# A change to a kernel

A Trainium2 kernel in raw Bass. Each change is traced through the code before it is run; then its result is given, and at the end why.

## The inputs

From the reference program:

~~~python
kernel_name = 'mk_gnn_preln_d2_gnn_r8_1e8d78'
~~~

The reference program's inputs, by name, type and shape:

~~~text
x: float32 [3750, 256]
src: int32 [120000]
dst: int32 [120000]
edge_type_8: int32 [120000]
L0_gnn_conv_weights: float32 [8, 4, 256, 64]
L0_gnn_attn_l: float32 [8, 4, 64]
L0_gnn_attn_r: float32 [8, 4, 64]
L0_gnn_h_bias: float32 [256]
L1_gnn_basis: float32 [4, 256, 256]
L1_gnn_comp: float32 [8, 4]
L1_gnn_loop_w: float32 [256, 256]
L1_gnn_h_bias: float32 [256]
L1_gnn_ln_gamma: float32 [256]
L1_gnn_ln_beta: float32 [256]
~~~

## The kernel

This version passes the check below. Parts that the changes do not touch are left out, as marked.

~~~python
from contextlib import ExitStack
import concourse.bass as bass
import numpy as np
from concourse import mybir
N, E, D, NREL, NH, HD = 3750, 120000, 256, 8, 4, 64
NB = 30
TAIL = N - (NB - 1) * 128
PAIRS = (E + NB * 255) // 256
CH = 2 * PAIRS
G = 32
GROUPS = [(k, min(G, CH - k)) for k in range(0, CH, G)]
KT = -(-CH // 128)
ER, EC = 125, 960
EP = E + 128
ROW0 = D + NH
FAR = 1048576.0
NEG = -1e30
CUT = 1e31
BIG = float(2.0**100)
F32, I32, BF16, FR = mybir.dt.float32, mybir.dt.int32, mybir.dt.bfloat16, mybir.dt.float32r
UPPER = -4096
ALU = mybir.AluOpType
ACT = mybir.ActivationFunctionType
AX = mybir.AxisListType.X
VE, TE = mybir.EngineType.DVE, mybir.EngineType.PE
class Queue:
    def __init__(self, sem, lag=0):
        self.items, self.sem, self.n, self.lag = [], sem, 0, lag
    def __call__(self, fn, *waits):
        if self.lag and self.n >= self.lag:
            waits = (*waits, (self.sem, self.n + 1 - self.lag))
        self.n += 1
        self.items.append((fn, waits, (self.sem, 1)))
        return (self.sem, self.n)
    def quiet(self, fn, *waits):
        self.items.append((fn, waits, None))
    def dma(self, stream, fn, *waits):
        stream[1] += 16
        self.items.append((fn, waits, (stream[0], 16)))
        return (stream[0], stream[1])
    def last(self):
        return (self.sem, self.n)
    def play(self, eng):
        seen = {}
        for fn, waits, inc in self.items:
            for w in waits:
                if w is not None and seen.get(w[0].num, 0) < w[1]:
                    eng.wait_ge(w[0], w[1])
                    seen[w[0].num] = w[1]
            ins = fn(eng)
            if inc is not None:
                ins.then_inc(inc[0], inc[1])
def program(nc, x, src, dst, et, w0, al, ar, hb0, basis, comp, loopw, hb1, gam, bet, out):
    tab0 = nc.dram_tensor("tab0", [NB * 128 * NREL, ROW0], F32).ap()
    tab1 = nc.dram_tensor("tab1", [NB * 128 * NREL, D], F32).ap()
    w1d = nc.dram_tensor("w1d", [128, 18 * 256], F32).ap()
    sdst = nc.dram_tensor("sdst", [EP, 1], F32).ap()
    skey = nc.dram_tensor("skey", [EP, 1], F32).ap()
    okey = nc.dram_tensor("okey", [E], F32).ap()
    place = nc.dram_tensor("place", [N, 1], F32).ap()
    dlt = nc.dram_tensor("dlt", [KT * 128, 128], BF16).ap()
    rtot = nc.dram_tensor("rtot", [ER], F32).ap()
    ctx = ExitStack()
    with ctx:
        def sb(name, shape, dt=F32):
            return ctx.enter_context(nc.sbuf_tensor(name, shape, dt))
        def sem(name):
            return ctx.enter_context(nc.semaphore(name))
        def stream(name):
            return [sem(name), 0]
        def over(name, shape, dt, at):
            return nc.alloc_sbuf_tensor_at(name, shape, dt, offset=at)[tuple(slice(None) for _ in shape)]
        X = sb("X", [128, NB, D])
        acc_at = nc.sbuf_base
        ACC = sb("ACC", [128, NB * ROW0])
        z_at = nc.sbuf_base
        Z = sb("Z", [128, 2 * G * ROW0])
        FE = Z[:, :].rearrange("p (s k f) -> p s k f", s=2, f=ROW0)
        ST = Z[:, 0:2 * NREL * ROW0].rearrange("p (s r f) -> p s r f", s=2, f=ROW0)
        z0 = 2 * NREL * ROW0
        W0 = Z[:, z0:z0 + 4096].rearrange("p (c n) -> p c n", c=2)
        BAS = Z[:, z0 + 4096:z0 + 6144].rearrange("p (c b o) -> p c b o", c=2, b=4)
        PRD = Z[:, z0 + 6144:z0 + 8192]
        OHZ = sb("OHZ", [128, 2 * G * 128])
        OH = OHZ[:, :].rearrange("p (s k d) -> p s k d", s=2, d=128)
        W1 = OHZ[:, 0:4608].rearrange("p (c n) -> p c n", c=2)
        DLB = OHZ[:, G * 128:].bitcast(BF16).rearrange("p (s k e) -> p s k e", s=2, e=128)
        ALR = (OHZ[:, 4800:6848], Z[:, z0 + 4096:z0 + 6144])
        DN, SN, TN, KN, JN = (OHZ[0:ER, EC * i:EC * (i + 1)] for i in range(5))
        TK = OHZ[:, 4800:5824].rearrange("p (t e) -> p t e", e=128)
        TL = OHZ[:, 5824:6848].rearrange("p (t e) -> p t e", e=128)
        H = OHZ[:, 6848:7360].rearrange("p (s f) -> p s f", s=2)
        HT = OHZ[:, 7360:7872].rearrange("p (s f) -> p s f", s=2)
        ER3 = sb("ER3", [128, 3, NB * 32], BF16)
        idb = sb("idb", [128, 128], BF16)
        DL = sb("DL", [128, KT * 128], BF16)
        KI = sb("KI", [128, KT * 128], I32)
        TD = sb("TD", [128, KT, 128])
        iob = sb("iob", [128, 128])
        ident = sb("ident", [128, 128])
        sel = sb("sel", [128, 4, 128])
        ones = sb("ones", [128, 128])
        k9, n9 = GROUPS[-1]
        sel9 = sb("sel9", [128, 4 * n9])
        rows = sb("rows", [128, 4, D])
        cmp_ = sb("cmp", [128, 32])
        wel = sb("wel", [128, 2, 64])
        weh = sb("weh", [128, 2, 64], FR)
        wex = sb("wex", [128, 2, 64], FR)
        WH = (over("wh0", [128, 2, 2048], FR, acc_at), over("wh1", [128, 2, 2304], FR, z_at + 4 * z0))
        WX = (over("wx0", [128, 2, 2048], FR, z_at + 4 * z0 + 32768), over("wx1", [128, 2, 2304], FR, z_at + 4 * z0 + 18432))
        HX = (over("hx0", [128, 2, 2, 256], FR, acc_at + 16384), over("hx1", [128, 2, 2, 256], FR, z_at + 4 * z0 + 36864))
        HM = [t[:, a:a + 512].rearrange("p (s f) -> p s f", s=2) for t, a in ((ACC, 5120), (OHZ, 5632))]
        MT = (ACC[:, 5632:7680], OHZ[:, 4608:5632])
# ... lines 115 to 124 left out
        kid = sb("kid", [128, KT])
# ... lines 126 to 141 left out
        b32 = sb("b32", [KT, 64], I32)
        ki7 = sb("ki7", [128, G], I32)
        TH = sb("TH", [128, G, NREL])
        ERM = sb("ERM", [128, G, 32])
        TLB = ERM[:, 0:16, :].rearrange("p k r -> p (k r)").bitcast(BF16).rearrange("p (t e) -> p t e", e=128)
        ERS = sb("ERS", [128, G * 4])
        EV = sb("EV", [128, G * 4])
        E2 = sb("E2", [128, G * 4])
        DTS = sb("DTS", [128, 128])
        QQ = sb("QQ", [128, 129])
        FW = sb("FW", [128, 128])
        BW = sb("BW", [128, 128])
        MX = sb("MX", [128, 128])
        ZR = sb("ZR", [128, 128])
        EX = sb("EX", [128, 128])
        PK = sb("PK", [128, 4])
        RV = sb("RV", [1, 4, 128])
        cont = sb("cont", [1, 128])
        sing = sb("sing", [1, 128])
        MK = sb("MK", [1, 4, 128])
        sf = sb("sf", [1, 128])
        tb = sb("tb", [1, 128])
        CF = sb("CF", [1, 2, 128])
        CC = sb("CC", [128, 2])
        g4 = sb("g4", [1, 8, 4])
        gdl = sb("gdl", [1, 4])
        sp4 = sb("sp4", [1, 4])
        F4 = sb("F4", [128, 4])
        nxi = sb("nxi", [ER, 1], I32)
        nxt = sb("nxt", [ER, 1])
        vio = sb("vio", [1, 1])
        flag = sb("flag", [1, 1], I32)
        qi = TH[0:ER, :, :].rearrange("p k r -> p (k r)").bitcast(I32).rearrange("p (a q) -> p a q", a=2)
        qf_ = ERM[0:ER, 0:16, :].rearrange("p k r -> p (k r)").rearrange("p (a q) -> p a q", a=4)
# ... lines 176 to 178 left out
        PB = [ctx.enter_context(nc.psum_tensor(f"PB{i}", [128, 512], F32)) for i in range(8)]
        V, S, P = (Queue(sem(f"s_{n}"), lag=2) for n in ("dve", "act", "pool"))
        T, Y = (Queue(sem(f"s_{n}")) for n in ("pe", "sp"))
        d_e, d_w, d_m = (stream(f"d_{n}") for n in ("edges", "weights", "misc"))
        d_a, d_b = stream("d_attn"), stream("d_basis")
        d_x = [stream(f"d_x{i}") for i in range(4)]
        d_key, d_dst, d_off, d_w1 = (stream(f"d_{n}") for n in ("key", "dst", "off", "w1"))
        d_dlt = stream("d_dlt")
        d_dlb = [stream("d_dlb0"), stream("d_dlb1")]
        d_tab = [stream("d_tab0"), stream("d_tab1")]
        d_fe = [stream("d_fe0"), stream("d_fe1")]
        d_out = stream("d_out")
        def v(fn, *w):
            return V(fn, V.last(), *w)
        zx = V(lambda e: e.memset(X[:, NB - 1, :], 0.0))
        zn = V(lambda e: e.memset(nxi[:, :], 1 << 20))
        full = (NB - 1) * 128
        got_x = {}
        def load_x(i, a, b):
            t = Y.dma(d_x[i], lambda e: e.dma_start(X[:, a:b, :], x[a * 128:b * 128, :].rearrange("(b p) f -> p b f", p=128)))
            got_x.update({k: t for k in range(a, b)})
# ... lines 200 to 211 left out
        for a, t in enumerate((al, ar)):
            got_a = S.dma(d_a, lambda e, a=a, t=t: e.dma_start(
                ALR[a], t.rearrange("(o r) h d -> o (r h d)", o=1).to_broadcast([128, 2048])))
        S.dma(d_m, lambda e: e.dma_start(
            cmp_[:, :], comp.rearrange("(o r) b -> o (r b)", o=1).to_broadcast([128, 32])))
        for i, t in enumerate((hb0, hb1, gam, bet)):
            got_m = S.dma(d_m, lambda e, i=i, t=t: e.dma_start(
                rows[:, i, :], t.rearrange("(o n) -> o n", o=1).to_broadcast([128, D])))
        P(lambda e: e.memset(ident[:, :], 0.0))
        P(lambda e: e.memset(sel[:, :, :], 0.0))
        P(lambda e: e.memset(ones[:, :], 1.0))
        P(lambda e: e.memset(zer[:, :], 0.0))
        P(lambda e: e.memset(QQ[:, :], 0.0))
        P(lambda e: e.memset(gdl[:, :], -1.0))
        P(lambda e: e.memset(sp4[:, :], 0.0))
        P(lambda e: e.memset(cnp[:, :], 0.0))
        P(lambda e: e.iota(iob[:, :], [[1, 128]], base=0, channel_multiplier=0,
                           allow_small_or_imprecise_dtypes=True))
        P(lambda e: e.iota(io30[:, :], [[1, NB]], base=0, channel_multiplier=0,
                           allow_small_or_imprecise_dtypes=True))
        c1 = P(lambda e: e.iota(kid[:, :], [[128, KT]], base=0, channel_multiplier=1,
                                allow_small_or_imprecise_dtypes=True))
        P(lambda e: e.affine_select(out=ident[:, :], in_=ident[:, :], compare_op=ALU.not_equal, fill=1.0,
                                    base=0, pattern=[[-1, 128]], channel_multiplier=1), c1)
        consts = P(lambda e: e.affine_select(
            out=sel[:, :, :].rearrange("p q (h k) -> p q h k", k=32),
            in_=sel[:, :, :].rearrange("p q (h k) -> p q h k", k=32), compare_op=ALU.not_equal, fill=1.0,
            base=0, pattern=[[-32, 4], [0, 4], [-1, 32]], channel_multiplier=1), c1)
        V(lambda e: e.tensor_copy(idb[:, :], ident[:, :]), consts)
        V(lambda e: e.tensor_copy(
            sel9[:, :].rearrange("p (h k) -> p h k", h=4),
            sel[:, (k9 // 32) % 4, :].rearrange("p (h k) -> p h k", k=32)[:, :, 0:n9]), consts)
        def norm_scale(a, b):
            v(lambda e: e.tensor_scalar(ve[:, a:b], mv[:, a:b, 1], 1e-5, None, ALU.add))
            t = S(lambda e: e.activation(sd[:, a:b], ve[:, a:b], ACT.Sqrt), V.last())
            V(lambda e: e.reciprocal(rs[:, a:b], sd[:, a:b]), t)
            return v(lambda e: e.scalar_tensor_tensor(nmr[:, a:b], mv[:, a:b, 0], -1.0, rs[:, a:b], ALU.mult, ALU.mult))
        def split(raw, hi, rest, tmp, *waits):
            m = V(lambda e: e.tensor_scalar(tmp.bitcast(I32), raw.bitcast(I32), UPPER, None, ALU.bitwise_and), V.last(), *waits)
            a = S(lambda e: e.activation(hi, tmp, ACT.Copy), m)
            return a, v(lambda e: e.tensor_tensor(rest, raw, tmp, ALU.subtract))
        def fold():
            done = [None, None]
            for i in range(8):
                a, c, u = i // 4, i // 2 % 2, i % 2
                n, o = slice(1024 * u, 1024 * u + 1024), 32 * a + 16 * u
                m = P(lambda e, n=n, a=a, c=c: e.tensor_tensor(PRD[:, n], W0[:, c, n], ALR[a][:, n], ALU.mult),
                      got_w, got_a, done[u])
                done[u] = V(lambda e, n=n, c=c, o=o: e.tensor_reduce(
                    wel[:, c, o:o + 16], PRD[:, n].rearrange("p (n d) -> p n d", d=HD), AX, ALU.add), m)
            return done[1]
        w0_split = {}
        def flat(t):
            return t.rearrange("p c n -> p (c n)")
        norm0 = {}
        def first_norm(k):
            if k in norm0:
                return norm0[k]
            a = k
            b = min(i for i in (6, 14, NB) if i > a)
            for k in range(a, b):
                V(lambda e, k=k: e.bn_stats(st6[:, k, :], X[:, k, :]), got_x[k])
                v(lambda e, k=k: e.bn_aggr(mv[:, k, :], st6[:, k, :]))
            t = norm_scale(a, b)
            norm0.update({k: t for k in range(a, b)})
            return t
# ... lines 278 to 293 left out
        def sort_if_needed(e):
# ... lines 295 to 297 left out
            def hold(s, to):
                e.wait_ge(s, to)
                e.sem_inc(q_1, 1)
            def chain(s, base):
                done = [0]
                def link(ins):
                    ins.then_inc(s, 1)
                    done[0] += 1
                    hold(s, base + done[0])
                return link, done
            def total(link, to):
                w = 64
                while w:
                    link(e.tensor_tensor(tree[:, 0:w], tree[:, 0:w], tree[:, w:2 * w], ALU.add))
                    w //= 2
                link(e.tensor_copy(to, tree[:, 0:1]))
            def piece(i, second):
# ... lines 315 to 320 left out
                hold(q_l[second], (i + 1) * (48 if second else 32))
                e.indirect_dma_start(cnt, None, place, bass.IndirectOffsetOnAxis(ap=di, axis=0)).then_inc(q_g[second], 16)
                link(e.tensor_copy(dcf, di))
                link(e.tensor_copy(drf[:, 0:ER], dr))
# ... lines 325 to 346 left out
            with e.If(e.value_load(flag[0:1, 0:1], min_val=0, max_val=E) > 0):
# ... lines 348 to 367 left out
                e.wait_ge(q_0, 48)
                e.dma_start(eq[:, 0:ER], rtot.rearrange("(o q) -> o q", o=1).to_broadcast([ER, ER])).then_inc(q_0, 16)
                e.wait_ge(q_0, 64)
                link(e.memset(tree, 0.0))
# ... lines 372 to 379 left out
        state = {}
        def edge_steps():
# ... lines 382 to 384 left out
            Y.dma(d_key, lambda e: e.dma_start(okey.rearrange("(p c) -> p c", c=EC), KN), k)
            Y.dma(d_dst, lambda e: e.dma_start(sdst[0:E, 0].rearrange("(p c) -> p c", c=EC), JN), f)
            yield
            pad = V(lambda e: e.memset(SN[0:1, 0:128], 0.0), k)
            pad2 = V(lambda e: e.memset(SN[0:1, 128:256], FAR), k)
            stored_k = Y.dma(d_key, lambda e: e.dma_start(skey[E:EP, 0].rearrange("(p c) -> p c", p=1), SN[0:1, 0:128]), pad)
            stored_d = Y.dma(d_dst, lambda e: e.dma_start(sdst[E:EP, 0].rearrange("(p c) -> p c", p=1), SN[0:1, 128:256]), pad2)
            V(lambda e: e.tensor_copy(stt[:, 0:1], zer[:, 0:1]), consts)
            for b in range(1, NB):
                v(lambda e, b=b: e.tensor_scalar(TN, JN, 128.0 * b, 0.0, ALU.is_lt, ALU.add,
                                                 accum_out=cnp[0:ER, b:b + 1]), f)
                if b % 2 == 0:
                    yield
            v(lambda e: e.tensor_copy(nxt[:, :], nxi[:, :]))
            v(lambda e: e.scalar_tensor_tensor(TN[:, 0:EC - 1], JN[:, 0:EC - 1], 0.0, JN[:, 1:EC], ALU.add, ALU.is_gt,
# ... lines 400 to 417 left out
            def over(t):
                return t[:, :].unsqueeze(1).to_broadcast([128, KT, NB])
# ... lines 420 to 443 left out
            for _ in range(4):
                yield
            loc = V(lambda e: e.tensor_tensor(TL[:, :, :], TD[:, :, :],
                                              lo[:, :].unsqueeze(2).to_broadcast([128, KT, 128]), ALU.subtract), got)
            cl = v(lambda e: e.tensor_copy(TLB[:, :, :], TL[:, :, :]))
            state["dlt"] = Y.dma(d_dlt, lambda e: e.dma_start(dlt.rearrange("(t p) e -> p t e", p=128), TLB[:, :, :]), cl)
            for t in range(KT):
                m1 = T(lambda e, t=t: e.transpose(PB[5][:, 256:384], TL[:, t, :], ident[:, :]), loc, state["free5"])
                m2 = T(lambda e, t=t: e.transpose(PB[5][:, 384:512], TK[:, t, :], ident[:, :]), got, state["free5"])
                V(lambda e, t=t: e.tensor_copy(DL[:, 128 * t:128 * t + 128], PB[5][:, 256:384]), m1, m2)
                state["free5"] = V(lambda e, t=t: e.tensor_copy(KI[:, 128 * t:128 * t + 128], PB[5][:, 384:512]), m2)
                yield
            state["edges"] = V.last()
        def w1_steps():
            for c in range(2):
                for r in range(NREL):
                    o = PRD[:, 256 * r:256 * r + 256]
                    P(lambda e, c=c, r=r, o=o: e.tensor_scalar(o, BAS[:, c, 0, :], cmp_[:, 4 * r:4 * r + 1], None, ALU.mult),
                      got_m, got_b, got_wel, state.get("w1"))
                    for b in range(1, 4):
                        P(lambda e, c=c, b=b, r=r: e.tensor_scalar(
                            MT[0][:, 512:768], BAS[:, c, b, :], cmp_[:, 4 * r + b:4 * r + b + 1], None, ALU.mult),
                          P.last(), *w0_split[3, 1], *split_e)
                        last = P(lambda e, o=o: e.tensor_tensor(o, o, MT[0][:, 512:768], ALU.add), P.last())
                    yield
                state["w1"] = Y.dma(d_w1, lambda e, c=c: e.dma_start(w1d[:, 2304 * c:2304 * c + 2048], PRD), last)
# ... lines 470 to 472 left out
        def table(layer, got_wts, norm, side=()):
# ... lines 474 to 478 left out
            def relu(b):
                s = b % 2
                hh[b] = S(lambda e: e.activation(H[:, s, :], X[:, b, :], ACT.Relu, bias=nmr[:, b:b + 1],
                                                 scale=rs[:, b:b + 1]),
                          norm(b), tr.get(b - 2), done.get(b - 2))
            def head(b):
# ... lines 485 to 493 left out
                cp[b] = v(lambda e: e.tensor_tensor(hx[:, 1, s, :], t, hm[:, s, :], ALU.subtract),
                          free.get(("mm", b - 2)))
            def product(b, o, n, parts, *waits):
                s, last = b % 2, None
                for i in range(2):
                    for c in range(2):
                        for u in range(2 - i):
                            last = T(lambda e, i=i, c=c, u=u: e.matmul(
                                o, hx[:, i, s, 128 * c:128 * c + 128], parts[u](c),
                                start=(i == 0 and c == 0 and u == 0), stop=(i == 1 and c == 1)),
                                hi[b], cp[b], *waits)
                return last
            def rows_of(b, j):
                s = b % 2
                m = product(b, PB[j][:, :], 512, [lambda c, w=w: w[:, c, 512 * j:512 * j + 512] for w in (wh, wx)],
                            *got_wts[j, 0], *got_wts[j, 1], free.get((j, b - 1)))
                o, i = ST[:, s, 2 * j:2 * j + 2, 0:D], PB[j][:, :].rearrange("p (r f) -> p r f", r=2)
                if j < 2:
                    free[(j, b)] = V(lambda e: e.tensor_copy(o, i), m, stored.get(b - 2))
                else:
                    free[(j, b)] = S(lambda e: e.activation(o, i, ACT.Copy), m, stored.get(b - 2))
# ... lines 515 to 555 left out
            for g in side:
                for _ in g:
                    pass
            return [stored[NB - 2], stored[NB - 1]], T.last(), S.last()
        state["free5"] = None
        w0_split.update({(4, c): split_e for c in range(2)})
        stored, pe_done, act_done = table(0, w0_split, first_norm, [edge_steps(), w1_steps()])
        ready0 = [*stored, pe_done, act_done, state["w1"], state["edges"], state["dlt"], V.last(), (d_key[0], d_key[1]), (d_dst[0], d_dst[1])]
        NG = len(GROUPS)
        summed = {}
        def fetch(g, tab, width, *waits):
            k0, n = GROUPS[g]
            for k in range(n):
                at = bass.IndirectOffsetOnAxis(ap=KI[:, k0 + k:k0 + k + 1], axis=0)
                t = P.dma(d_fe[g % 2], lambda e, k=k, at=at: e.indirect_dma_start(
                    FE[:, g % 2, k, 0:width], None, tab, at), summed.get((g - 2, k // 8)), *waits)
            return t
        places, banks, bank_free, pend = {}, (6, 7, 1), [None, None, None], []
        turn = 0
        def load_places(g):
            k0, n = GROUPS[g]
            top = (NB - 1) * ROW0
            def load(e):
                two = nc.values_load_multi_w_load_instructions(
                    b260[k0 // 128:k0 // 128 + 1, k0 % 128 // 4:(k0 % 128 + n) // 4], engines=[VE],
                    min_val=0, max_val=top << 16 | top)[1]
                places[g] = [nc.s_assert_within(e.snap(h), 0, top, skip_runtime_bounds_check_because=
                                                "a half is the offset of one of NB blocks")
                             for t in two for h in (t & 65535, t >> 16)]
            V.quiet(load)
        def flush():
            while pend:
                pend.pop(0)[1]()
        def pairs(g, first, end, width, slot, ready):
            nonlocal turn
            for q in range(first, end):
# ... lines 592 to 602 left out
                def add(q=q, p=p, m=m, j=j):
                    def go(e):
                        a = ACC[:, bass.ds(places[g][q], width)]
                        return e.tensor_tensor(a, a, p, ALU.add)
                    bank_free[j] = v(go, m)
# ... lines 608 to 611 left out
        row_free, et_free, cf_free = None, None, None
        def load_targets(g, *waits):
            k0, n = GROUPS[g]
            dlb[g] = Y.dma(d_dlb[g % 2], lambda e: e.dma_start(
                DLB[:, g % 2, 0:n, :].rearrange("p k e -> p (k e)"),
                dlt[k0:k0 + n, :].rearrange("(o k) e -> o (k e)", o=1).to_broadcast([128, n * 128])), *waits)
        def turned(g):
            n = GROUPS[g][1]
            d = DLB[:, g % 2, 0:n, :].rearrange("p k e -> p (k e)")
            oht[g] = V(lambda e: e.tensor_scalar(d, d, kid[:, 0:1], None, ALU.is_equal), dlb[g])
        lanes = {}
        def load_lanes(g):
            k0, n = GROUPS[g]
            T.quiet(lambda e: lanes.update({g: nc.values_load_multi_w_load_instructions(
                b32[k0 // 128:k0 // 128 + 1, k0 % 128 // 2:(k0 % 128 + n) // 2], engines=[TE],
                min_val=0, max_val=(NB - 1) * 32)[1]}))
        def target_scores(g):
            n = GROUPS[g][1]
            for q in range(n // 2):
                for k in (2 * q, 2 * q + 1):
                    for i in range(3):
                        m = T(lambda e, q=q, k=k, i=i: e.matmul(
                            PB[2 + k // 16][:, 32 * (k % 16):32 * (k % 16) + 32], DLB[:, g % 2, k, :],
                            ER3[:, i, bass.ds(lanes[g][q], 32)], start=(i == 0), stop=(i == 2)), oht[g], ps_er)
                er_done[g, q // 8] = m
                yield
# ... lines 638 to 649 left out
        def types(g):
            nonlocal ps_er
            k0, n = GROUPS[g]
            V(lambda e: e.tensor_scalar(ki7[:, 0:n], KI[:, k0:k0 + n], 7, None, ALU.bitwise_and), V.last())
            v(lambda e: e.tensor_tensor(TH[:, 0:n, :], ki7[:, 0:n].unsqueeze(2).to_broadcast([128, n, NREL]),
                                        iob[:, 0:NREL].unsqueeze(1).to_broadcast([128, n, NREL]), ALU.is_equal))
            for c in range(0, n, 16):
                w = min(16, n - c)
                ps_er = v(lambda e, c=c, w=w: e.tensor_tensor(
                    ERM[:, c:c + w, :].rearrange("p k (r h) -> p (k r) h", h=4),
                    PB[2 + c // 16][:, 0:32 * w].rearrange("p (a h) -> p a h", h=4),
                    TH[:, c:c + w, :].rearrange("p k r -> p (k r)").unsqueeze(2).to_broadcast([128, w * NREL, 4]),
                    ALU.mult), er_done[g, c // 16])
            v(lambda e: e.tensor_reduce(ERS[:, 0:4 * n].rearrange("p (k h) -> p k h", h=4),
                                        ERM[:, 0:n, :].rearrange("p k (r h) -> p k h r", h=4), AX, ALU.add))
        def head_rows(n):
            return (lambda t: t.rearrange("p (h k) -> p h k", h=4),
                    lambda t: t.rearrange("p (h k) -> p h k", h=4)[:, :, 0],
                    lambda t: t.rearrange("p (h k) -> p h k", h=4)[:, :, n - 1])
        c0, cgv, g0, m0, fz, fe, fm, s0 = (g4[:, i, :] for i in range(8))
        def targets(g):
            nonlocal et_free, row_free
            k0, n = GROUPS[g]
            R = 4 * n
            hk, first, final = head_rows(n)
            sl = sel[:, (k0 // 32) % 4, :] if n == G else sel9[:, :]
            d = T(lambda e: e.matmul(PB[4][0:R, 128:256], sl, TD[:, k0 // 128, :], start=True, stop=True), et_free)
            et_free = V(lambda e: e.tensor_scalar(DTS[0:R, :], PB[4][0:R, 128:256], BIG, None, ALU.mult), d, V.last())
            v(lambda e: e.tensor_tensor(QQ[0:R, 1:128], DTS[0:R, 0:127], DTS[0:R, 1:128], ALU.subtract))
            pk = V(lambda e: e.tensor_copy(PK[0:R, 2:4], DTS[0:R, 0:128:127]))
            for i in (2, 3):
                t = T(lambda e, i=i: e.transpose(PB[5][0:1, 128 * i:128 * i + R], PK[0:R, i:i + 1], ident[0:R, 0:R]),
                      pk, row_free)
            yield
            row_free = V(lambda e: e.tensor_copy(
                RV[:, 2:4, 0:R], PB[5][0:1, 256:512].rearrange("p (a r) -> p a r", r=128)[:, :, 0:R]), t)
            df, dl, co, si = RV[:, 2, 0:R], RV[:, 3, 0:R], cont[:, 0:R], sing[:, 0:R]
            ga, gb, mf, mb = (MK[:, i, 0:R] for i in range(4))
            v(lambda e: e.tensor_tensor(hk(co)[:, :, 1:n], hk(df)[:, :, 1:n], hk(dl)[:, :, 0:n - 1], ALU.is_equal))
            V(lambda e: e.tensor_tensor(first(co), first(df), gdl[:, :], ALU.is_equal))
            V(lambda e: e.tensor_tensor(si, df, dl, ALU.is_equal))
            V(lambda e: e.memset(final(gb), -CUT))
            yield
            v(lambda e: e.tensor_copy(gdl[:, :], final(dl)))
            V(lambda e: e.tensor_tensor(ga, co, si, ALU.mult))
            V(lambda e: e.tensor_tensor(hk(gb)[:, :, 0:n - 1], hk(si)[:, :, 0:n - 1], hk(co)[:, :, 1:n], ALU.mult))
            V(lambda e: e.tensor_scalar(ga, ga, 1.0, CUT, ALU.subtract, ALU.mult))
            V(lambda e: e.tensor_scalar(hk(gb)[:, :, 0:n - 1], hk(gb)[:, :, 0:n - 1], 1.0, CUT, ALU.subtract, ALU.mult))
            yield
            V(lambda e: e.tensor_scalar(mf, co, 1.0, CUT, ALU.subtract, ALU.mult))
            V(lambda e: e.tensor_copy(s0, first(ga)))
            V(lambda e: e.tensor_copy(c0, first(mf)))
            V(lambda e: e.memset(first(ga), -CUT))
            v(lambda e: e.tensor_copy(hk(mb)[:, :, 0:n - 1], hk(mf)[:, :, 1:n]))
            V(lambda e: e.memset(final(CF[:, 1, 0:R]), -CUT), cf_free)
        def attend(g, fetched):
            nonlocal et_free, row_free, cf_free
            k0, n = GROUPS[g]
            R, s = 4 * n, g % 2
            hk, first, final = head_rows(n)
            v(lambda e: e.tensor_tensor(EV[:, 0:R].rearrange("p (h k) -> p k h", h=4), FE[:, s, 0:n, D:ROW0],
                                        ERS[:, 0:R].rearrange("p (k h) -> p k h", h=4), ALU.add), fetched)
            ev = v(lambda e: e.scalar_tensor_tensor(E2[:, 0:R], EV[:, 0:R], 0.2, EV[:, 0:R], ALU.mult, ALU.max))
            m = T(lambda e: e.transpose(PB[4][0:R, 0:128], E2[:, 0:R], ident[:, :]), ev, et_free)
            et_, etr = PB[4][0:R, 0:128], PB[4][0:R, 127::-1]
            qf, qb = QQ[0:R, 0:128], QQ[0:R, 128:0:-1]
            v(lambda e: e.tensor_tensor(cgv, c0, sp4[:, :], ALU.add))
            V(lambda e: e.tensor_tensor(g0, s0, sp4[:, :], ALU.add))
            yield
            v(lambda e: e.tensor_tensor_scan(FW[0:R, :], qf, et_, NEG, ALU.add, ALU.max), m)
            V(lambda e: e.tensor_tensor_scan(BW[0:R, 127::-1], qb, etr, NEG, ALU.add, ALU.max))
            v(lambda e: e.tensor_copy(PK[0:R, 0:1], FW[0:R, 127:128]))
            pk = v(lambda e: e.tensor_copy(PK[0:R, 1:2], BW[0:R, 0:1]))
            for i in range(2):
                t = T(lambda e, i=i: e.transpose(PB[5][0:1, 128 * i:128 * i + R], PK[0:R, i:i + 1], ident[0:R, 0:R]),
                      pk, row_free)
            yield
            row_free = V(lambda e: e.tensor_copy(
                RV[:, 0:2, 0:R], PB[5][0:1, 0:256].rearrange("p (a r) -> p a r", r=128)[:, :, 0:R]), t)
            L, B = RV[:, 0, 0:R], RV[:, 1, 0:R]
            ga, gb, mf, mb = (MK[:, i, 0:R] for i in range(4))
            Fr, Br = CF[:, 0, 0:R], CF[:, 1, 0:R]
            v(lambda e: e.tensor_tensor(first(L), first(L), g0, ALU.max))
            V(lambda e: e.tensor_tensor_scan(tb[:, R - 1::-1] if R == 128 else tb[:, 0:R][:, ::-1],
                                             gb[:, ::-1], B[:, ::-1], NEG, ALU.add, ALU.max))
            v(lambda e: e.tensor_tensor_scan(sf[:, 0:R], ga, L, NEG, ALU.add, ALU.max))
            V(lambda e: e.tensor_tensor(hk(Br)[:, :, 0:n - 1], hk(mb)[:, :, 0:n - 1], hk(tb[:, 0:R])[:, :, 1:n], ALU.add))
            V(lambda e: e.tensor_copy(first(Fr), cgv))
            cf = V(lambda e: e.tensor_tensor(hk(Fr)[:, :, 1:n], hk(mf)[:, :, 1:n], hk(sf[:, 0:R])[:, :, 0:n - 1], ALU.add))
            for i in range(2):
                t = T(lambda e, i=i: e.matmul(PB[4][0:R, 256 + i:257 + i], CF[:, i, 0:R], ones[0:1, 0:1], start=True, stop=True), cf)
            cf_free = t
            V(lambda e: e.tensor_tensor(m0, cgv, first(tb[:, 0:R]), ALU.max))
            V(lambda e: e.tensor_copy(sp4[:, :], final(sf[:, 0:R])))
            v(lambda e: e.tensor_tensor(fz, cgv, m0, ALU.subtract))
            z = v(lambda e: e.tensor_tensor(fz, fz, first(cont[:, 0:R]), ALU.mult))
            yield
            v(lambda e: e.tensor_copy(CC[0:R, :], PB[4][0:R, 256:258]), t)
            v(lambda e: e.tensor_tensor_scan(FW[0:R, :], qf, et_, CC[0:R, 0:1], ALU.add, ALU.max))
            V(lambda e: e.tensor_tensor_scan(BW[0:R, 127::-1], qb, etr, CC[0:R, 1:2], ALU.add, ALU.max))
            v(lambda e: e.tensor_tensor(MX[0:R, :], FW[0:R, :], BW[0:R, :], ALU.max))
            z2 = v(lambda e: e.tensor_tensor(ZR[0:R, :], et_, MX[0:R, :], ALU.subtract))
            fx = S(lambda e: e.activation(fe, fz, ACT.Exp), z)
            xr = S(lambda e: e.activation(EX[0:R, :], ZR[0:R, :], ACT.Exp), z2)
            wt = T(lambda e: e.transpose(PB[4][:, 256:256 + R], EX[0:R, :], ident[0:R, 0:R]), xr)
            if g:
                u = V(lambda e: e.tensor_scalar(fm, fe, 1.0, None, ALU.subtract), fx)
                f = T(lambda e: e.matmul(PB[4][:, 400:404], OH[0:1, 0, 0, :], fm, start=True, stop=True), u, ohs[g, 0])
            yield
            if g:
                v(lambda e: e.tensor_scalar(F4[:, :], PB[4][:, 400:404], 1.0, None, ALU.add), f)
            et_free = v(lambda e: e.tensor_copy(
                FE[:, s, 0:n, D:ROW0], PB[4][:, 256:256 + R].rearrange("p (h k) -> p k h", h=4)), wt)
        def scale_rows(g, c):
            s, w = g % 2, min(8, GROUPS[g][1] - c)
            f = FE[:, s, c:c + w, 0:D].rearrange("p k (h d) -> p k h d", h=4)
            t = V(lambda e: e.tensor_tensor(
                f, f, FE[:, s, c:c + w, D:ROW0].unsqueeze(3).to_broadcast([128, w, 4, HD]), ALU.mult), et_free)
            for k in range(c, c + w):
                scaled[g, k] = t
        def rescale(g):
            reg = {}
            def load(e):
                reg[0] = places[g][0]
                reg[1] = e.snap(reg[0] + D, min_val=D, max_val=(NB - 1) * ROW0 + D)
            def scale(e):
                a = ACC[:, bass.ds(reg[0], D)].rearrange("p (h d) -> p h d", h=4)
                return e.tensor_tensor(a, a, F4[:, :].unsqueeze(2).to_broadcast([128, 4, HD]), ALU.mult)
            def scale4(e):
                a = ACC[:, bass.ds(reg[1], 4)]
                return e.tensor_tensor(a, a, F4[:, :], ALU.mult)
            V.quiet(load)
            v(scale)
            V(scale4)
        def weighted(g, first, end):
            yield from pairs(g, first, end, ROW0, 0, lambda k: (scaled[g, k], ohs[g, k]))
        def between(g):
# ... lines 787 to 801 left out
            if g + 1 < NG:
                yield from target_scores(g + 1)
        def run(gen, steps=None):
            while steps is None or steps > 0:
                if next(gen, gen) is gen:
                    return
                if steps is not None:
                    steps -= 1
        got = {g: fetch(g, tab0, ROW0, *ready0) for g in range(2)}
        for g in range(2):
            load_targets(g, *ready0)
        load_lanes(0)
        V(lambda e: e.memset(ACC[:, :], 0.0), pe_done, act_done)
        turned(0)
        run(target_scores(0))
        types(0)
        run(targets(0))
        load_lanes(1)
        load_places(0)
        for g in range(NG):
            n = GROUPS[g][1]
            side = between(g)
            for i, _ in enumerate(attend(g, got[g])):
                flush()
                run(side, 3 if i else 1)
            run(side, 10)
            flush()
            scale_rows(g, 0)
            early = weighted(g, 0, min(8, n) // 2)
            run(early, 3)
            run(side)
            if g:
                rescale(g)
            for c in range(8, n, 8):
                scale_rows(g, c)
                flush()
                run(early)
            flush()
            if g + 1 < NG:
                types(g + 1)
                run(targets(g + 1))
                load_places(g + 1)
            if g + 2 < NG:
                load_lanes(g + 2)
        run(early)
        run(weighted(NG - 1, 4, n // 2))
        flush()
        end0 = T.last()
# ... lines 850 to 869 left out
        def norm(b):
            if b not in norm1:
                norm1[b] = finish(b)
            return norm1[b]
        stored, pe_done, act_done = table(1, w1_split, norm)
        ready1 = [*stored, pe_done, act_done, V.last()]
        def onehot(g, *waits):
            k0, n = GROUPS[g]
            return V(lambda e: e.tensor_tensor(
                OH[:, g % 2, 0:n, :], DL[:, k0:k0 + n].unsqueeze(2).to_broadcast([128, n, 128]),
                iob[:, :].unsqueeze(1).to_broadcast([128, n, 128]), ALU.is_equal), *waits)
        summed.clear()
        got = {0: fetch(0, tab1, D, *ready1), 1: fetch(1, tab1, D, *ready1)}
# ... lines 883 to 912 left out
        def _(eng):
            Y.play(eng)
        @block.gpsimd
        def _(eng):
            P.play(eng)
        @block.vector
        def _(eng):
            V.play(eng)
        @block.scalar
        def _(eng):
            S.play(eng)
        @block.tensor
        def _(eng):
            T.play(eng)
_INS = ['x', 'src', 'dst', 'edge_type_8', 'L0_gnn_conv_weights', 'L0_gnn_attn_l', 'L0_gnn_attn_r', 'L0_gnn_h_bias',
        'L1_gnn_basis', 'L1_gnn_comp', 'L1_gnn_loop_w', 'L1_gnn_h_bias', 'L1_gnn_ln_gamma', 'L1_gnn_ln_beta']
def kernel(**inputs):
# ... lines 930 to 933 left out
    for name in _INS:
        a = np.ascontiguousarray(inputs[name])
        arrays[f"in_{name}"] = a
        args.append(nc.dram_tensor(f"in_{name}", a.shape, mybir.dt.from_np(a.dtype), kind="ExternalInput").ap())
    o = nc.dram_tensor("out_0", (N, D), F32, kind="ExternalOutput").ap()
# ... lines 939 to 942 left out
~~~

## The check

Each version is built for the chip and then run in the instruction-level simulator with its race detector on. The run must end, and the outputs must be finite and agree with the reference within bounds. A version can fail by a data race, a semaphore race, a deadlock, NaN or inf, wrong values, a read of memory that it has not written, or a refusal by the build. The simulator fills memory that was never written with NaN and refuses most reads of bytes that still belong to an earlier tile.

## Change 1, to the kernel above

~~~diff
--- before.py
+++ after.py
@@ -59,6 +59,10 @@
     okey = nc.dram_tensor("okey", [E], F32).ap()
     place = nc.dram_tensor("place", [N, 1], F32).ap()
     dlt = nc.dram_tensor("dlt", [KT * 128, 128], BF16).ap()
+    qd = nc.dram_tensor("qd", [KT * 128, 127], F32).ap()
+    lastd = nc.dram_tensor("lastd", [1 + KT * 128], F32).ap()
+    contd = nc.dram_tensor("contd", [KT * 128 + 1], F32).ap()
+    maskd = nc.dram_tensor("maskd", [6, KT * 128], F32).ap()
     rtot = nc.dram_tensor("rtot", [ER], F32).ap()
     ctx = ExitStack()
     with ctx:
@@ -98,10 +102,7 @@
         TD = sb("TD", [128, KT, 128])
         iob = sb("iob", [128, 128])
         ident = sb("ident", [128, 128])
-        sel = sb("sel", [128, 4, 128])
         ones = sb("ones", [128, 128])
-        k9, n9 = GROUPS[-1]
-        sel9 = sb("sel9", [128, 4 * n9])
         rows = sb("rows", [128, 4, D])
         cmp_ = sb("cmp", [128, 32])
         wel = sb("wel", [128, 2, 64])
@@ -147,24 +148,23 @@
         ERS = sb("ERS", [128, G * 4])
         EV = sb("EV", [128, G * 4])
         E2 = sb("E2", [128, G * 4])
-        DTS = sb("DTS", [128, 128])
         QQ = sb("QQ", [128, 129])
         FW = sb("FW", [128, 128])
         BW = sb("BW", [128, 128])
         MX = sb("MX", [128, 128])
         ZR = sb("ZR", [128, 128])
         EX = sb("EX", [128, 128])
-        PK = sb("PK", [128, 4])
-        RV = sb("RV", [1, 4, 128])
-        cont = sb("cont", [1, 128])
-        sing = sb("sing", [1, 128])
-        MK = sb("MK", [1, 4, 128])
+        PK = sb("PK", [128, 2])
+        RV = sb("RV", [1, 2, 128])
+        MK = sb("MK", [1, 6, 128])
+        MA = sb("MA", [128, 6, KT])
+        MB = sb("MB", [128, 4, KT])
+        MC = sb("MC", [128, 2, KT])
         sf = sb("sf", [1, 128])
         tb = sb("tb", [1, 128])
         CF = sb("CF", [1, 2, 128])
         CC = sb("CC", [128, 2])
         g4 = sb("g4", [1, 8, 4])
-        gdl = sb("gdl", [1, 4])
         sp4 = sb("sp4", [1, 4])
         F4 = sb("F4", [128, 4])
         nxi = sb("nxi", [ER, 1], I32)
@@ -183,7 +183,9 @@
         d_a, d_b = stream("d_attn"), stream("d_basis")
         d_x = [stream(f"d_x{i}") for i in range(4)]
         d_key, d_dst, d_off, d_w1 = (stream(f"d_{n}") for n in ("key", "dst", "off", "w1"))
-        d_dlt = stream("d_dlt")
+        d_dlt, d_mk, d_qd = stream("d_dlt"), stream("d_mk"), stream("d_qd")
+        d_m1, d_m2, d_m3, d_m4 = (stream(f"d_m{i}") for i in range(4))
+        d_gm, d_gq = stream("d_gm"), stream("d_gq")
         d_dlb = [stream("d_dlb0"), stream("d_dlb1")]
         d_tab = [stream("d_tab0"), stream("d_tab1")]
         d_fe = [stream("d_fe0"), stream("d_fe1")]
@@ -218,11 +220,9 @@
             got_m = S.dma(d_m, lambda e, i=i, t=t: e.dma_start(
                 rows[:, i, :], t.rearrange("(o n) -> o n", o=1).to_broadcast([128, D])))
         P(lambda e: e.memset(ident[:, :], 0.0))
-        P(lambda e: e.memset(sel[:, :, :], 0.0))
         P(lambda e: e.memset(ones[:, :], 1.0))
         P(lambda e: e.memset(zer[:, :], 0.0))
         P(lambda e: e.memset(QQ[:, :], 0.0))
-        P(lambda e: e.memset(gdl[:, :], -1.0))
         P(lambda e: e.memset(sp4[:, :], 0.0))
         P(lambda e: e.memset(cnp[:, :], 0.0))
         P(lambda e: e.iota(iob[:, :], [[1, 128]], base=0, channel_multiplier=0,
@@ -231,16 +231,18 @@
                            allow_small_or_imprecise_dtypes=True))
         c1 = P(lambda e: e.iota(kid[:, :], [[128, KT]], base=0, channel_multiplier=1,
                                 allow_small_or_imprecise_dtypes=True))
-        P(lambda e: e.affine_select(out=ident[:, :], in_=ident[:, :], compare_op=ALU.not_equal, fill=1.0,
-                                    base=0, pattern=[[-1, 128]], channel_multiplier=1), c1)
-        consts = P(lambda e: e.affine_select(
-            out=sel[:, :, :].rearrange("p q (h k) -> p q h k", k=32),
-            in_=sel[:, :, :].rearrange("p q (h k) -> p q h k", k=32), compare_op=ALU.not_equal, fill=1.0,
-            base=0, pattern=[[-32, 4], [0, 4], [-1, 32]], channel_multiplier=1), c1)
+        consts = P(lambda e: e.affine_select(out=ident[:, :], in_=ident[:, :], compare_op=ALU.not_equal, fill=1.0,
+                                             base=0, pattern=[[-1, 128]], channel_multiplier=1), c1)
         V(lambda e: e.tensor_copy(idb[:, :], ident[:, :]), consts)
-        V(lambda e: e.tensor_copy(
-            sel9[:, :].rearrange("p (h k) -> p h k", h=4),
-            sel[:, (k9 // 32) % 4, :].rearrange("p (h k) -> p h k", k=32)[:, :, 0:n9]), consts)
+        def chunk_masks():
+            i = MA[:, 0, :].bitcast(I32)
+            v(lambda e: e.tensor_copy(i, kid[:, :]), consts)
+            v(lambda e: e.tensor_scalar(i, i, G - 1, None, ALU.bitwise_and))
+            v(lambda e: e.tensor_copy(MA[:, 1, :], i))
+            v(lambda e: e.tensor_scalar(MC[:, 0, :], MA[:, 1, :], 0.0, None, ALU.is_gt))
+            v(lambda e: e.tensor_scalar(MA[:, 1, :], MA[:, 1, :], G - 1.0, None, ALU.is_lt))
+            v(lambda e: e.tensor_scalar(MA[:, 2, :], kid[:, :], CH - 1.0, None, ALU.not_equal))
+            v(lambda e: e.tensor_tensor(MC[:, 1, :], MA[:, 1, :], MA[:, 2, :], ALU.mult))
         def norm_scale(a, b):
             v(lambda e: e.tensor_scalar(ve[:, a:b], mv[:, a:b, 1], 1e-5, None, ALU.add))
             t = S(lambda e: e.activation(sd[:, a:b], ve[:, a:b], ACT.Sqrt), V.last())
@@ -389,6 +391,8 @@
             pad2 = V(lambda e: e.memset(SN[0:1, 128:256], FAR), k)
             stored_k = Y.dma(d_key, lambda e: e.dma_start(skey[E:EP, 0].rearrange("(p c) -> p c", p=1), SN[0:1, 0:128]), pad)
             stored_d = Y.dma(d_dst, lambda e: e.dma_start(sdst[E:EP, 0].rearrange("(p c) -> p c", p=1), SN[0:1, 128:256]), pad2)
+            state["minus"] = V(lambda e: e.memset(MK[0:1, 0, 0:1], -1.0))
+            chunk_masks()
             V(lambda e: e.tensor_copy(stt[:, 0:1], zer[:, 0:1]), consts)
             for b in range(1, NB):
                 v(lambda e, b=b: e.tensor_scalar(TN, JN, 128.0 * b, 0.0, ALU.is_lt, ALU.add,
@@ -447,13 +451,49 @@
                                               lo[:, :].unsqueeze(2).to_broadcast([128, KT, 128]), ALU.subtract), got)
             cl = v(lambda e: e.tensor_copy(TLB[:, :, :], TL[:, :, :]))
             state["dlt"] = Y.dma(d_dlt, lambda e: e.dma_start(dlt.rearrange("(t p) e -> p t e", p=128), TLB[:, :, :]), cl)
+            state["td"], state["tk"] = got, None
             for t in range(KT):
                 m1 = T(lambda e, t=t: e.transpose(PB[5][:, 256:384], TL[:, t, :], ident[:, :]), loc, state["free5"])
                 m2 = T(lambda e, t=t: e.transpose(PB[5][:, 384:512], TK[:, t, :], ident[:, :]), got, state["free5"])
                 V(lambda e, t=t: e.tensor_copy(DL[:, 128 * t:128 * t + 128], PB[5][:, 256:384]), m1, m2)
                 state["free5"] = V(lambda e, t=t: e.tensor_copy(KI[:, 128 * t:128 * t + 128], PB[5][:, 384:512]), m2)
                 yield
-            state["edges"] = V.last()
+            state["edges"] = state["tk"] = V.last()
+            yield from mask_steps()
+        def by_chunk(t):
+            return t.rearrange("(t p) -> p t", p=128)
+        def mask_steps():
+            df, dl, dp, cn = (MB[:, i, :] for i in range(4))
+            ga, gb, mf, mb, co, gr = (MA[:, i, :] for i in range(6))
+            v(lambda e: e.tensor_copy(df, TD[:, :, 0]), state["td"])
+            o = v(lambda e: e.tensor_copy(dl, TD[:, :, 127]))
+            q = TK[:, :, 0:127]
+            v(lambda e: e.tensor_tensor(q, TD[:, :, 0:127], TD[:, :, 1:128], ALU.subtract), state["tk"])
+            d = v(lambda e: e.tensor_scalar(q, q, BIG, None, ALU.mult))
+            Y.dma(d_m1, lambda e: e.dma_start(lastd[0:1].rearrange("(a b) -> a b", a=1), MK[0:1, 0, 0:1]), state["minus"])
+            t = Y.dma(d_m1, lambda e: e.dma_start(by_chunk(lastd[1:1 + KT * 128]), dl), o)
+            state["qd"] = Y.dma(d_qd, lambda e: e.dma_start(qd.rearrange("(t p) e -> p t e", p=128), q), d)
+            t = Y.dma(d_m2, lambda e: e.dma_start(dp, by_chunk(lastd[0:KT * 128])), t)
+            yield
+            yield
+            v(lambda e: e.tensor_tensor(co, df, dp, ALU.is_equal), t)
+            o = V.last()
+            Y.dma(d_m3, lambda e: e.dma_start(contd[KT * 128:].rearrange("(a b) -> a b", a=1), MK[0:1, 0, 0:1]), state["minus"])
+            t = Y.dma(d_m3, lambda e: e.dma_start(by_chunk(contd[0:KT * 128]), co), o)
+            t = Y.dma(d_m4, lambda e: e.dma_start(cn, by_chunk(contd[1:1 + KT * 128])), t)
+            v(lambda e: e.tensor_tensor(dl, df, dl, ALU.is_equal))
+            v(lambda e: e.tensor_tensor(gr, co, dl, ALU.mult))
+            v(lambda e: e.tensor_tensor(ga, gr, MC[:, 0, :], ALU.mult))
+            yield
+            yield
+            v(lambda e: e.tensor_tensor(gb, dl, cn, ALU.mult), t)
+            v(lambda e: e.tensor_tensor(gb, gb, MC[:, 1, :], ALU.mult))
+            v(lambda e: e.tensor_scalar(MA[:, 0:2, :], MA[:, 0:2, :], 1.0, CUT, ALU.subtract, ALU.mult))
+            v(lambda e: e.tensor_scalar(gr, gr, 1.0, CUT, ALU.subtract, ALU.mult))
+            v(lambda e: e.tensor_scalar(mf, co, 1.0, CUT, ALU.subtract, ALU.mult))
+            o = v(lambda e: e.tensor_scalar(mb, cn, 1.0, CUT, ALU.subtract, ALU.mult))
+            for i in range(6):
+                state["mk"] = Y.dma(d_mk, lambda e, i=i: e.dma_start(by_chunk(maskd[i]), MA[:, i, :]), o)
         def w1_steps():
             for c in range(2):
                 for r in range(NREL):
@@ -560,7 +600,7 @@
         state["free5"] = None
         w0_split.update({(4, c): split_e for c in range(2)})
         stored, pe_done, act_done = table(0, w0_split, first_norm, [edge_steps(), w1_steps()])
-        ready0 = [*stored, pe_done, act_done, state["w1"], state["edges"], state["dlt"], V.last(), (d_key[0], d_key[1]), (d_dst[0], d_dst[1])]
+        ready0 = [*stored, pe_done, act_done, state["w1"], state["edges"], state["dlt"], state["qd"], state["mk"], V.last(), (d_key[0], d_key[1]), (d_dst[0], d_dst[1])]
         NG = len(GROUPS)
         summed = {}
         def fetch(g, tab, width, *waits):
@@ -666,42 +706,18 @@
             return (lambda t: t.rearrange("p (h k) -> p h k", h=4),
                     lambda t: t.rearrange("p (h k) -> p h k", h=4)[:, :, 0],
                     lambda t: t.rearrange("p (h k) -> p h k", h=4)[:, :, n - 1])
-        c0, cgv, g0, m0, fz, fe, fm, s0 = (g4[:, i, :] for i in range(8))
-        def targets(g):
-            nonlocal et_free, row_free
+        cgv, g0, m0, fz, fe, fm = (g4[:, i, :] for i in range(6))
+        got_mk, got_q = {}, {}
+        def load_masks(g, *waits):
             k0, n = GROUPS[g]
-            R = 4 * n
-            hk, first, final = head_rows(n)
-            sl = sel[:, (k0 // 32) % 4, :] if n == G else sel9[:, :]
-            d = T(lambda e: e.matmul(PB[4][0:R, 128:256], sl, TD[:, k0 // 128, :], start=True, stop=True), et_free)
-            et_free = V(lambda e: e.tensor_scalar(DTS[0:R, :], PB[4][0:R, 128:256], BIG, None, ALU.mult), d, V.last())
-            v(lambda e: e.tensor_tensor(QQ[0:R, 1:128], DTS[0:R, 0:127], DTS[0:R, 1:128], ALU.subtract))
-            pk = V(lambda e: e.tensor_copy(PK[0:R, 2:4], DTS[0:R, 0:128:127]))
-            for i in (2, 3):
-                t = T(lambda e, i=i: e.transpose(PB[5][0:1, 128 * i:128 * i + R], PK[0:R, i:i + 1], ident[0:R, 0:R]),
-                      pk, row_free)
-            yield
-            row_free = V(lambda e: e.tensor_copy(
-                RV[:, 2:4, 0:R], PB[5][0:1, 256:512].rearrange("p (a r) -> p a r", r=128)[:, :, 0:R]), t)
-            df, dl, co, si = RV[:, 2, 0:R], RV[:, 3, 0:R], cont[:, 0:R], sing[:, 0:R]
-            ga, gb, mf, mb = (MK[:, i, 0:R] for i in range(4))
-            v(lambda e: e.tensor_tensor(hk(co)[:, :, 1:n], hk(df)[:, :, 1:n], hk(dl)[:, :, 0:n - 1], ALU.is_equal))
-            V(lambda e: e.tensor_tensor(first(co), first(df), gdl[:, :], ALU.is_equal))
-            V(lambda e: e.tensor_tensor(si, df, dl, ALU.is_equal))
-            V(lambda e: e.memset(final(gb), -CUT))
-            yield
-            v(lambda e: e.tensor_copy(gdl[:, :], final(dl)))
-            V(lambda e: e.tensor_tensor(ga, co, si, ALU.mult))
-            V(lambda e: e.tensor_tensor(hk(gb)[:, :, 0:n - 1], hk(si)[:, :, 0:n - 1], hk(co)[:, :, 1:n], ALU.mult))
-            V(lambda e: e.tensor_scalar(ga, ga, 1.0, CUT, ALU.subtract, ALU.mult))
-            V(lambda e: e.tensor_scalar(hk(gb)[:, :, 0:n - 1], hk(gb)[:, :, 0:n - 1], 1.0, CUT, ALU.subtract, ALU.mult))
-            yield
-            V(lambda e: e.tensor_scalar(mf, co, 1.0, CUT, ALU.subtract, ALU.mult))
-            V(lambda e: e.tensor_copy(s0, first(ga)))
-            V(lambda e: e.tensor_copy(c0, first(mf)))
-            V(lambda e: e.memset(first(ga), -CUT))
-            v(lambda e: e.tensor_copy(hk(mb)[:, :, 0:n - 1], hk(mf)[:, :, 1:n]))
-            V(lambda e: e.memset(final(CF[:, 1, 0:R]), -CUT), cf_free)
+            for i in range(6):
+                got_mk[g] = Y.dma(d_gm, lambda e, i=i: e.dma_start(
+                    MK[:, i, 0:4 * n].rearrange("p (h k) -> p h k", h=4),
+                    maskd[i:i + 1, k0:k0 + n].unsqueeze(1).to_broadcast([1, 4, n])), *waits)
+        def load_steps(g, *waits):
+            k0, n = GROUPS[g]
+            for h in range(4):
+                got_q[g] = Y.dma(d_gq, lambda e, h=h: e.dma_start(QQ[n * h:n * h + n, 1:128], qd[k0:k0 + n, :]), *waits)
         def attend(g, fetched):
             nonlocal et_free, row_free, cf_free
             k0, n = GROUPS[g]
@@ -713,10 +729,12 @@
             m = T(lambda e: e.transpose(PB[4][0:R, 0:128], E2[:, 0:R], ident[:, :]), ev, et_free)
             et_, etr = PB[4][0:R, 0:128], PB[4][0:R, 127::-1]
             qf, qb = QQ[0:R, 0:128], QQ[0:R, 128:0:-1]
-            v(lambda e: e.tensor_tensor(cgv, c0, sp4[:, :], ALU.add))
-            V(lambda e: e.tensor_tensor(g0, s0, sp4[:, :], ALU.add))
-            yield
-            v(lambda e: e.tensor_tensor_scan(FW[0:R, :], qf, et_, NEG, ALU.add, ALU.max), m)
+            ga, gb, mf, mb, co, gr = (MK[:, i, 0:R] for i in range(6))
+            v(lambda e: e.tensor_tensor(cgv, first(mf), sp4[:, :], ALU.add), got_mk[g])
+            V(lambda e: e.tensor_tensor(g0, first(gr), sp4[:, :], ALU.add))
+            V(lambda e: e.memset(final(CF[:, 1, 0:R]), -CUT), cf_free)
+            yield
+            v(lambda e: e.tensor_tensor_scan(FW[0:R, :], qf, et_, NEG, ALU.add, ALU.max), m, got_q[g])
             V(lambda e: e.tensor_tensor_scan(BW[0:R, 127::-1], qb, etr, NEG, ALU.add, ALU.max))
             v(lambda e: e.tensor_copy(PK[0:R, 0:1], FW[0:R, 127:128]))
             pk = v(lambda e: e.tensor_copy(PK[0:R, 1:2], BW[0:R, 0:1]))
@@ -727,7 +745,6 @@
             row_free = V(lambda e: e.tensor_copy(
                 RV[:, 0:2, 0:R], PB[5][0:1, 0:256].rearrange("p (a r) -> p a r", r=128)[:, :, 0:R]), t)
             L, B = RV[:, 0, 0:R], RV[:, 1, 0:R]
-            ga, gb, mf, mb = (MK[:, i, 0:R] for i in range(4))
             Fr, Br = CF[:, 0, 0:R], CF[:, 1, 0:R]
             v(lambda e: e.tensor_tensor(first(L), first(L), g0, ALU.max))
             V(lambda e: e.tensor_tensor_scan(tb[:, R - 1::-1] if R == 128 else tb[:, 0:R][:, ::-1],
@@ -742,12 +759,16 @@
             V(lambda e: e.tensor_tensor(m0, cgv, first(tb[:, 0:R]), ALU.max))
             V(lambda e: e.tensor_copy(sp4[:, :], final(sf[:, 0:R])))
             v(lambda e: e.tensor_tensor(fz, cgv, m0, ALU.subtract))
-            z = v(lambda e: e.tensor_tensor(fz, fz, first(cont[:, 0:R]), ALU.mult))
+            z = v(lambda e: e.tensor_tensor(fz, fz, first(co), ALU.mult))
+            if g + 1 < NG:
+                load_masks(g + 1, z)
             yield
             v(lambda e: e.tensor_copy(CC[0:R, :], PB[4][0:R, 256:258]), t)
             v(lambda e: e.tensor_tensor_scan(FW[0:R, :], qf, et_, CC[0:R, 0:1], ALU.add, ALU.max))
             V(lambda e: e.tensor_tensor_scan(BW[0:R, 127::-1], qb, etr, CC[0:R, 1:2], ALU.add, ALU.max))
             v(lambda e: e.tensor_tensor(MX[0:R, :], FW[0:R, :], BW[0:R, :], ALU.max))
+            if g + 1 < NG:
+                load_steps(g + 1, V.last())
             z2 = v(lambda e: e.tensor_tensor(ZR[0:R, :], et_, MX[0:R, :], ALU.subtract))
             fx = S(lambda e: e.activation(fe, fz, ACT.Exp), z)
             xr = S(lambda e: e.activation(EX[0:R, :], ZR[0:R, :], ACT.Exp), z2)
@@ -815,7 +836,8 @@
         turned(0)
         run(target_scores(0))
         types(0)
-        run(targets(0))
+        load_masks(0, *ready0)
+        load_steps(0, *ready0)
         load_lanes(1)
         load_places(0)
         for g in range(NG):
@@ -824,9 +846,9 @@
             for i, _ in enumerate(attend(g, got[g])):
                 flush()
                 run(side, 3 if i else 1)
+            scale_rows(g, 0)
             run(side, 10)
             flush()
-            scale_rows(g, 0)
             early = weighted(g, 0, min(8, n) // 2)
             run(early, 3)
             run(side)
@@ -839,7 +861,6 @@
             flush()
             if g + 1 < NG:
                 types(g + 1)
-                run(targets(g + 1))
                 load_places(g + 1)
             if g + 2 < NG:
                 load_lanes(g + 2)
~~~

### Trace

1. The hunks, in order.
 - DRAM `qd`, `lastd`, `contd` and `maskd` are added.
 - SBUF `sel`, `sel9`, `DTS`, `cont`, `sing` and `gdl` go. `PK` and `RV` shrink, `MK` grows to 6 rows, and `MA`, `MB`, `MC` are added.
 - Eight DMA streams are added.
 - The Pool memsets of `sel` and `gdl` go, and `consts` becomes the `ident` select. `chunk_masks` is new.
 - `edge_steps` sets MK[0,0,0] to -1, calls `chunk_masks`, and ends with `mask_steps`.
 - `ready0` gains `state["qd"]` and `state["mk"]`.
 - `targets` is replaced by `load_masks` and `load_steps`, and `attend` reads `MK` and `QQ` from them.
 - `scale_rows(g, 0)` moves before `run(side, 10)`, and the `targets` calls go.

2. Sizes. PAIRS = 127650 // 256 = 498, CH = 996, KT = 8, NG = 32. The last group is k0 = 992, n = 4, R = 16. Removed bytes per partition: 2048 + 64 + 512 + 8 + 1024 + 512 + 512 + 16. Added: 1024 + 192 + 128 + 64. SBUF shrinks. The fixed addresses come from `acc_at` and `z_at`, taken before these tensors, so they do not move.

3. `consts`. Does its count still cover the `QQ`, `kid` and `ones` writes? The select waits `c1`, the count of all earlier Pool instructions, and adds the next one. `chunk_masks` reads `kid` after waiting `consts`. The first V copy of `ident` also waits it, so every later V token carries the Pool memsets.

4. `chunk_masks`. `kid` at (p,t) is 128t+p. `i` is the int view of MA row 0, masked with 31. MC0 is 1 unless the index is 0. MC1 is 0 at index 31 and at chunk 995. Chunks 0, 31 and 995 give (0,1), (1,0) and (1,0). Each op uses `v`, which waits the previous count. MA rows 0 to 2 are scratch here and are rewritten later by V. The int32 AND has the form of the one on `ki7`.

5. `mask_steps`, first part. `TD` is read after `got`, the token on which `loc` reads it. `q` overwrites `TK`: do the PE transposes still read it? Each `KI` copy waits `m2`, MATMULs finish in order, and `state["tk"]` is V's count after the last copy. `TD` is not aliased by `q`. Old order: multiply by 2^100, then subtract. New: subtract, then multiply. Scaling by a power of two is exact, and FAR gives 2^120, which is finite. The values are equal.

6. The neighbour shift. lastd[0] = -1 and lastd[1+k] = dl[k], on d_m1, 16 then 32. The load of `dp` waits 32, the whole total, so both writes have landed; no intermediate value is used. dp[0] = -1 replaces `gdl`; dp[32] = dl[31], the old carry between groups. `dl` is then overwritten by V: the DMA that reads it was counted in d_m1 = 32, d_m2 followed, and V waited d_m2 for `co`. contd[k] = co[k], contd[1024] = -1, and `cn` waits d_m3 = 32. cn[1023] = -1 gives a finite -2e31 in an unused chunk.

7. Formulas. ga = co·single·MC0, so a group's first entry becomes -CUT, as the old memset gave. gb = single·next co·MC1, so the last entry becomes -CUT, chunk 995 included. `gr` holds the unmasked first value, the old `s0`; first(mf) is the old `c0`. mb[k] = mf[k+1] for k < n-1; its last entry is not read, as `hk(Br)` stops at n-1. Six stores to `maskd` wait `o`, and `state["mk"]` is their full total of 96.

8. Does `load_masks(0)` overwrite the -1 in MK[0,0,0] while a DMA reads it? Both readers lie in d_m1 = 32 and d_m3 = 32, waited through d_m2 and d_m4 before V computes the masks that `state["mk"]` stores. `ready0` includes `state["mk"]`, so the bytes are free. `TK` lies in OHZ[4800:5824], inside `DLB` (from 4096). `load_targets` waits `ready0`, which now includes `state["qd"]`. Whether an unseen line of `table` writes that range cannot be seen.

9. Could Sync and V wait in a cycle? Every wait names a token made by an earlier append: d_m2 on d_m1, `co` on d_m2, d_m3 on `o`, `gb` on d_m4. With in-order queues and such references no cycle forms. Eight more semaphores are small against the 256 on the core, of which some are reserved.

10. `load_masks` in the loop. g = 0: six DMAs, d_gm = 96; V waits 96 at `cgv`. `load_masks(1, z)` raises it to 192, after `z`. The readers of `MK` are `cgv`, `g0`, the two mask scans, the `Br` and `Fr` adds and `z` itself, all V before or at `z`, and `z` waits all earlier V work. At g = 31 the shape is [1,4,4] on both sides, offsets 0 to 15, and the head layout n = 4 agrees. No load follows.

11. `load_steps`. d_gq is 64 per group: 64, 1088 at g = 16, 2048 at g = 31. Rows n·h to n·h+n hold chunks k0 onward, matching the (h k) order of `E2` transposed. Columns 0 and 128 keep the Pool zeros. The next load waits the `MX` op, a `v` after both second scans, the last readers of `qf` and `qb`. The last group writes rows 0 to 15 only, and R = 16 reads just those.

12. PSUM after the removals. PB[4] columns 128:256 are unused in the attention now. `m` waits `ev` and `et_free`, the last V read of PB[4]; at g = 0 `ev` follows the `ACC` memset that waited `pe_done` and `act_done`. PB[5] transposes wait `pk` and `row_free`; at g = 0 `pk` comes after V's `KI` copies. `RV` keeps two rows. The `CF` memset waits `cf_free`, and the later `Br` and `Fr` writes are behind it on V.

13. Moved `scale_rows(g, 0)`. `et_free` is set after the last yield, and the loop exhausts the generator first. The op touches FE slot g%2 and waits `et_free`. Adds flushed after it read PSUM and `ACC`, so no bytes are shared. `rescale(g)` still comes after the flush. V ops in the unseen part of `between` cannot be checked.

14. Legality. `by_chunk` DMAs have a DRAM last step of 128 elements, one descriptor per element: 1024 in all, 64 per engine over 16, far under 65,535. The DMA page of the Trainium skill calls this slow, not wrong. SBUF sides keep partitions in dim 0. Whether the builder's flag for such a pattern is set lies in unseen lines. `not_equal` as a V compare is a plain ALU op.

15. Weighing. The riskiest new access is the prefetch of `MK` for g+1 during group g, closed by `load_masks(g + 1, z)`; the `QQ` prefetch is closed by the `MX` token. No printed line leaves a fault. The remaining doubt is the strided DMAs and the unseen parts. The forecast is a pass.

Verdict before the run: it passes the check (chance of passing: 84 in 100).

### Result

The version passed the check.

## Why change 1 passed

A near version failed with a semaphore race:

~~~text
SemaphoreRace: DVE (I-8930) waits for semaphore $119 d_mk >= 48, which can be met by SP (I-177) (incremented it to 16), SP (I-179) (incremented it to 32), SP (I-183) (incremented it to 48) and also by SP (I-177) (incremented it to 16), SP (I-179) (incremented it to 32), SP (I-184) (incremented it to 64): on hardware the wait may pass after either.
~~~

From that version to this one:

~~~diff
--- before.py
+++ after.py
@@ -185,4 +185,5 @@
         d_key, d_dst, d_off, d_w1 = (stream(f"d_{n}") for n in ("key", "dst", "off", "w1"))
         d_dlt, d_mk, d_qd = stream("d_dlt"), stream("d_mk"), stream("d_qd")
+        d_m1, d_m2, d_m3, d_m4 = (stream(f"d_m{i}") for i in range(4))
         d_gm, d_gq = stream("d_gm"), stream("d_gq")
         d_dlb = [stream("d_dlb0"), stream("d_dlb1")]
@@ -470,15 +471,15 @@
             v(lambda e: e.tensor_tensor(q, TD[:, :, 0:127], TD[:, :, 1:128], ALU.subtract), state["tk"])
             d = v(lambda e: e.tensor_scalar(q, q, BIG, None, ALU.mult))
-            Y.dma(d_mk, lambda e: e.dma_start(lastd[0:1].rearrange("(a b) -> a b", a=1), MK[0:1, 0, 0:1]), state["minus"])
-            t = Y.dma(d_mk, lambda e: e.dma_start(by_chunk(lastd[1:1 + KT * 128]), dl), o)
+            Y.dma(d_m1, lambda e: e.dma_start(lastd[0:1].rearrange("(a b) -> a b", a=1), MK[0:1, 0, 0:1]), state["minus"])
+            t = Y.dma(d_m1, lambda e: e.dma_start(by_chunk(lastd[1:1 + KT * 128]), dl), o)
             state["qd"] = Y.dma(d_qd, lambda e: e.dma_start(qd.rearrange("(t p) e -> p t e", p=128), q), d)
-            t = Y.dma(d_mk, lambda e: e.dma_start(dp, by_chunk(lastd[0:KT * 128])), t)
+            t = Y.dma(d_m2, lambda e: e.dma_start(dp, by_chunk(lastd[0:KT * 128])), t)
             yield
             yield
             v(lambda e: e.tensor_tensor(co, df, dp, ALU.is_equal), t)
             o = V.last()
-            Y.dma(d_mk, lambda e: e.dma_start(contd[KT * 128:].rearrange("(a b) -> a b", a=1), MK[0:1, 0, 0:1]), state["minus"])
-            t = Y.dma(d_mk, lambda e: e.dma_start(by_chunk(contd[0:KT * 128]), co), o)
-            t = Y.dma(d_mk, lambda e: e.dma_start(cn, by_chunk(contd[1:1 + KT * 128])), t)
+            Y.dma(d_m3, lambda e: e.dma_start(contd[KT * 128:].rearrange("(a b) -> a b", a=1), MK[0:1, 0, 0:1]), state["minus"])
+            t = Y.dma(d_m3, lambda e: e.dma_start(by_chunk(contd[0:KT * 128]), co), o)
+            t = Y.dma(d_m4, lambda e: e.dma_start(cn, by_chunk(contd[1:1 + KT * 128])), t)
             v(lambda e: e.tensor_tensor(dl, df, dl, ALU.is_equal))
             v(lambda e: e.tensor_tensor(gr, co, dl, ALU.mult))
~~~

The weakest place is the two neighbour shifts through DRAM. Sync stores `lastd`, loads `dp`, and then stores -1 into `contd[KT * 128:]`. That last store waits only `state["minus"]`, so it can be in flight together with the `dp` load.

In the near version both increment `d_mk`. V's wait for `co`, at 48, can be met by the store while `dp` has not landed. The message shows this: I-183 brings the count to 48, or I-184 completes without it. I-183 is likely the `dp` load and I-184 likely the `contd` end store.

Here `d_m2` counts only the `dp` load, and `d_m4` only the `cn` load. The store pairs on `d_m1` and `d_m3` are waited at 32, their whole total. `d_mk` keeps the six `maskd` stores, waited at 96. The message gives the rule: a wait must not be reachable by an increment that it does not count and that is ordered neither after the wait nor after the increments it counts. The DMA page of the Trainium skill says the same of transfers in flight on one semaphore, since completion is not FIFO.

The reused streams hold too. `load_masks(g + 1, z)` follows V's wait on `got_mk[g]`, and `load_steps(g + 1, V.last())` follows the wait on `got_q[g]`. Each group's full count is in before the next group starts.

On a chip. No chip run of this version is shown, and a pass in the simulator leaves that open.

The trace in hindsight. The forecast was right. Steps 6 and 9 carried it: step 6 found the `dp` load waiting `d_m1` at its whole total, and `cn` waiting `d_m3` at 32, and with step 9 they put V's waits for `co` and `gb` on `d_m2` and `d_m4`. Neither step says that each of these two streams counts a single load. It did not name the `contd` end store as the rival increment. Steps 10 and 11 closed the reused streams through `z` and the `MX` token. The recount of sizes, masks and semaphore values agrees. The pass settles, for build and simulator, the strided `by_chunk` DMAs of step 14 and the doubts about `table` in step 8 and `between` in step 13, which rested on left-out lines.

To carry over. When a change chains DMAs through DRAM, list for each semaphore every DMA that can be in flight at a wait, including a small store with an early dependency. The awaited value must be the total of all of them, except those ordered after the increments that the wait counts.
